# A change to a kernel

A Trainium2 kernel in Tile for eight cores. Each change is traced through the code before it is run; then its result is given, and at the end why.

## The inputs

From the reference program:

~~~python
kernel_name = 'mk_macaron_d1_jaxref_r8_1f7e15'
_drawn_inputs = setup_float32
def setup_float32(seed: int=0):
    np.random.seed(seed)
    _w = jnp.asarray
    def _L0_attn_setup():
        import jax, jax.numpy as jnp
        import numpy as np
        from math import log2, floor
        HEADS = 16
        DIM_HEAD = 64
        SCALE = DIM_HEAD ** (-0.5)
        def _get_slopes(heads):
            def pow2_slopes(n):
                start = 2 ** (-2 ** (-(log2(n) - 3)))
                return [start * start ** i for i in range(n)]
            if log2(heads).is_integer():
                return pow2_slopes(heads)
            c = 2 ** floor(log2(heads))
            return pow2_slopes(c) + pow2_slopes(2 * c)[0::2][:heads - c]
        key = jax.random.key(0)
        k1, k2, k3 = jax.random.split(key, 3)
        b, n, dim = (2, 256, 128)
        inner = HEADS * DIM_HEAD
        x = jax.random.normal(k1, (b, n, dim), dtype=jnp.float32)
        w_qkv = jax.random.normal(k2, (dim, 3 * inner), dtype=jnp.float32) * dim ** (-0.5)
        w_out = jax.random.normal(k3, (inner, dim), dtype=jnp.float32) * inner ** (-0.5)
        b_out = jnp.zeros((dim,), dtype=jnp.float32)
        return {'x': x, 'w_qkv': w_qkv, 'w_out': w_out, 'b_out': b_out}
    _L0_attn_in = _L0_attn_setup()
    def _L0_ffn_setup():
        import jax, jax.numpy as jnp
        import numpy as np
        import math
        BETA = 0.9
        THRESHOLD = 1.0
        NUM_STEPS = 5
        ALPHA = 2.0
        @jax.custom_vjp
        def spike_fn(u):
            return (u > 0).astype(u.dtype)
        def _spike_fwd(u):
            return (spike_fn(u), u)
        def _spike_bwd(u, g):
            s = jnp.pi / 2.0 * ALPHA * u
            return (g * (ALPHA / 2.0) / (1.0 + s * s),)
        spike_fn.defvjp(_spike_fwd, _spike_bwd)
        key = jax.random.key(0)
        k1, k2, k3 = jax.random.split(key, 3)
        n_embd = 128
        x = jax.random.normal(k1, (4, 256, n_embd), dtype=jnp.float32)
        W_fc = jax.random.normal(k2, (4 * n_embd, n_embd), dtype=jnp.float32) / math.sqrt(n_embd)
        W_proj = jax.random.normal(k3, (n_embd, 4 * n_embd), dtype=jnp.float32) / math.sqrt(4 * n_embd)
        return {'x': x, 'W_fc': W_fc, 'W_proj': W_proj}
    _L0_ffn_in = _L0_ffn_setup()
    _d = {'L0_attn_x': _L0_attn_in['x'], 'L0_attn_w_qkv': _L0_attn_in['w_qkv'], 'L0_attn_w_out': _L0_attn_in['w_out'], 'L0_attn_b_out': _L0_attn_in['b_out'], 'L0_ffn_W_fc': _L0_ffn_in['W_fc'], 'L0_ffn_W_proj': _L0_ffn_in['W_proj']}
    _x0 = _d['L0_attn_x']
    _d['L0_attn_x'] = jax.random.normal(jax.random.fold_in(jax.random.key(0), 1), (16, 512, 128), dtype=_x0.dtype)
    del _x0
    return _d
def setup_float32(seed=0):
    import zlib
    import numpy as np
    out = dict(_drawn_inputs(seed))
    spreads = {'L0_attn_b_out': (0.0, 0.1)}
    factors = {}
    for name, (base, spread) in spreads.items():
        noise = np.random.default_rng([zlib.crc32(name.encode()), seed]).standard_normal(out[name].shape)
        drawn = base * np.exp(spread * noise) if base else spread * noise
        out[name] = jnp.asarray(drawn.astype(out[name].dtype))
    for name, factor in factors.items():
        out[name] = (out[name] * factor).astype(out[name].dtype)
    return out
def setup_inputs():
    return {k: jnp.asarray(v).astype(jnp.bfloat16) for k, v in setup_float32(0).items()}
~~~

## The kernel

This version passes the check below. Parts that the changes do not touch are left out, as marked.

~~~python
import math
from contextlib import ExitStack
import numpy as np
import ml_dtypes
import concourse.bass as bass
import concourse.tile as tile
from concourse import mybir
BF = mybir.dt.bfloat16
F32 = mybir.dt.float32
OP = mybir.AluOpType
ACTF = mybir.ActivationFunctionType
NCORES = 8
H = 16
LIM0 = 1.0
DH = 64
D = 128
NTOK = 512
EPS = 1e-5
VW = 66
HV = 4
def input_shard_spec():
    return {"L0_attn_x": (("core_a", "core_b", "hbm"), None, None)}
def _slopes():
    start = 2.0 ** (-(2.0 ** -(math.log2(H) - 3)))
    return [start * start**i for i in range(H)]
def _spikes(y):
    mem, cnt, reset = 0.0, 0, 0.0
    for _ in range(5):
        reset = 1.0 if mem > 1.0 else 0.0
        mem = 0.9 * mem + y - reset
        cnt += 1 if mem > 1.0 else 0
    return cnt
def _lif_thresholds():
    ts = []
    for k in range(1, 6):
        lo, hi = 0.0, 3.0
        for _ in range(80):
            mid = 0.5 * (lo + hi)
            if _spikes(mid) >= k:
                hi = mid
            else:
                lo = mid
        ts.append(hi)
    return ts
def _alibi_weights():
    sl = np.array(_slopes())
    w = np.zeros((128, 4, H))
    jl = np.arange(128)[:, None]
    for jb in range(4):
        w[:, jb, :HV] = np.exp(sl[None, :HV] * (jl - 127) + 40.0)
        w[:, jb, HV:] = np.exp(sl[None, HV:] * (jb * 128 + jl - 511) + 40.0)
    return w
ENG = ("PE", "ACT", "DVE", "POOL")
UNITS = [(0, 0), (0, 1), (1, 0), (1, 1)]
ANY = ["m", "o", "s"]
MASK_DVE = False
SPLIT_A = [False, False, False, False]
FUSED_A = [False, False, False, False]
FUSED_C = [False, False, False, False]
SPLIT_C = [False, False, False, True]
RSTD_ACT = ["a00", "a00n", "a01", "a01n", "a10", "a11", "a10n", "a11n", "c00", "c01", "c10", "c11"]
MERGE_O = False
WARM = 6
SLOTS = {"m": 2, "o": 2, "s": 2, "x": 2, "p": 4, "h": 3, "r": 4, "t": 2}
XN_ACT = []
NORM2 = [[], [], [], []]
READY = {"x0": 2400.0, "x1": 3300.0, "wfc": 2950.0, "ident": 3100.0, "wpj": 3800.0, "wk": 4600.0, "wq": 5400.0, "alibi": 5600.0,
         "wv": 6300.0, **{f"warm{i}": 7000.0 + 650.0 * i for i in range(14)}, "cap": 6500.0, "wout": 7800.0}
SWITCH = 109.0
PRIO = None
PICK = None
class Buf:
    def __init__(self, pools, shape, dt):
        self.pools, self.shape, self.dt = pools, shape, dt
        self.left, self.pool, self.t = 0, None, None
class Op:
    __slots__ = ("alts", "reads", "writes", "bufs", "prio", "cp", "start", "eng", "n", "r")
    def __init__(self, alts, reads, writes, bufs, prio):
        self.alts, self.reads, self.writes, self.bufs, self.prio = alts, reads, writes, bufs, prio
        for b in bufs:
            b.left += 1
def _lat(src, dst):
    if src == dst:
        return {"PE": 0.0, "DVE": 125.0, "ACT": 140.0, "POOL": 100.0}[src]
    return 230.0 if src == "PE" else 190.0
def is_s(o):
    return o.writes[0][0] == "S" and "PE" in o.alts
def plan(ops, ready, slots, prio, pick):
    writer = {}
    for i, o in enumerate(ops):
        o.n, o.r = i, None
        for w in o.writes:
            writer[w] = o
    users = {}
    for o in ops:
        for r in o.reads:
            users.setdefault(r, []).append(o)
    need = {o.n: len({r for r in o.reads if r in writer}) for o in ops}
    topo = [o for o in ops if need[o.n] == 0]
    for o in topo:
        for v in [v for w in o.writes for v in users.get(w, ())]:
# ... lines 102 to 104 left out
    for o in reversed(topo):
        tail = 0.0
        for w in o.writes:
            for v in users.get(w, ()):
                tail = max(tail, v.cp + 150.0)
        o.cp = tail + min(c for c, _ in o.alts.values())
    for o in ops:
        o.prio = prio[o.n] if prio else 15000.0 * o.prio[1] - o.cp
        if pick and pick[o.n] >= 0:
            e = list(o.alts)[pick[o.n]]
            o.alts = {e: o.alts[e]}
    done = {k: (t, None) for k, t in ready.items()}
    missing = {o.n: len({r for r in o.reads if r not in done}) for o in ops}
    free = {e: 0.0 for e in ENG}
    avail = {p: [0.0] * n for p, n in slots.items()}
# ... lines 120 to 125 left out
    def rdy(o, e):
        if o.r is None:
            o.r = {q: max([done[k][0] + (_lat(done[k][1], q) if done[k][1] else 0.0) for k in o.reads], default=0.0) for q in o.alts}
        return o.r[e]
    n_done, last_s = 0, False
    while n_done < len(ops):
        nxt = float("inf")
        progress = False
        for e in ENG:
            if free[e] > t:
                nxt = min(nxt, free[e])
                continue
            first = None
            for o in pend + [None]:
                if e == "PE" and first is not None:
                    if o is None or o.prio > first.prio + 1500.0:
                        o = first
                    elif is_s(o) != last_s:
                        continue
                if o is None:
                    break
                if e not in o.alts:
                    continue
                r = rdy(o, e)
                if r > t:
                    nxt = min(nxt, r)
                    continue
                c = o.alts[e][0]
                better = False
                for e2, (c2, _) in o.alts.items():
                    if e2 != e and max(t, free[e2], rdy(o, e2)) + c2 < t + c - 1:
                        better = True
                if better:
                    continue
                need = [b for b in o.bufs if id(b) not in held]
                pick, ok = {}, True
                used = {}
                for b in need:
                    found = None
                    for p in b.pools:
                        cand = [s for s in range(len(avail[p])) if avail[p][s] <= t and (p, s) not in used]
                        if cand:
                            found = (p, cand[0])
                            break
                        for v in avail[p]:
                            if t < v < float("inf"):
                                nxt = min(nxt, v)
                    if not found:
                        ok = False
                        break
                    used[found] = 1
                    pick[id(b)] = found
                if not ok:
                    continue
                if e == "PE":
                    if first is None and is_s(o) != last_s:
                        first = o
                        continue
                    c += SWITCH if is_s(o) != last_s else 0.0
                    last_s = is_s(o)
# ... lines 186 to 197 left out
                for w in o.writes:
                    done[w] = (t + c, e)
                    for v in users.get(w, ()):
                        missing[v.n] -= 1
                pend = [q for q in pend if q is not o]
                new = {v.n: v for w in o.writes for v in users.get(w, ()) if missing[v.n] == 0 and not hasattr(v, "start")}
                pend = sorted(pend + [v for v in new.values() if v not in pend], key=lambda q: q.prio)
                out.append(o)
                n_done += 1
                progress = True
                nxt = min(nxt, free[e])
                break
        if not progress:
            if nxt == float("inf"):
                raise RuntimeError(f"stuck at {t}: {[(q.reads, q.writes, [b.pools for b in q.bufs], q.alts.keys()) for q in pend][:12]} {avail}")
            t = nxt
    return sorted(out, key=lambda o: (o.start, o.n)), max(free.values())
def kernel(tc, ins, outs):
    nc = tc.nc
    x, wqkv, wout = ins["L0_attn_x"], ins["L0_attn_w_qkv"], ins["L0_attn_w_out"]
    bout, wfc, wproj = ins["L0_attn_b_out"], ins["L0_ffn_W_fc"], ins["L0_ffn_W_proj"]
    out = outs[0]
    thr = _lif_thresholds()
    sl = _slopes()
    aw = _alibi_weights()
    ident_d = nc.inline_tensor(np.eye(128).astype(ml_dtypes.bfloat16), name="ident_c")
    dec = np.zeros((128, 3, HV))
    for d in range(3):
        for h in range(HV):
            dec[:, d, h] = np.exp(-128.0 * (d + 1) * sl[h])
    aw_d = nc.inline_tensor(np.concatenate([aw.reshape(128, 64), dec.reshape(128, 12)], axis=1).astype(np.float32), name="alibi_c")
    ii, jj = np.arange(NTOK)[:, None], np.arange(NTOK)[None, :]
    rel_np = np.where(jj <= ii, jj - ii, -1e30).astype(np.float32).reshape(4, 128, NTOK).transpose(1, 0, 2).reshape(128, -1)
    rel_d = nc.inline_tensor(np.ascontiguousarray(rel_np), name="rel_c")
    slp_d = nc.inline_tensor(np.tile(np.array(sl, np.float32), (128, 1)), name="slopes_c")
    cap_np = np.where(np.arange(128)[None, :] >= np.arange(128)[:, None], 3.0e38, 0.0)
    cap_d = nc.inline_tensor(np.tile(cap_np, (1, 2)).astype(ml_dtypes.bfloat16), name="cap_c")
    pid_groups = [list(range(NCORES))]
    units = UNITS
    last = units[-1]
    with (
        tc.sbuf_pool(name="const", bufs=1) as cp,
        tc.sbuf_pool(name="big", bufs=1) as bp,
        tc.sbuf_pool(name="safe", bufs=1) as sfp,
        ExitStack() as slot_pools,
    ):
        slot = {(p, i): slot_pools.enter_context((tc.psum_pool if p in "mos" else tc.sbuf_pool)(name=f"{p}{i}", bufs=1))
                for p, n in SLOTS.items() for i in range(n)}
        ps_m, ps_s = slot["m", 0], slot["s", 0]
        xs = bp.tile([128, 2, 2, 2, D], BF, name="xs")
        ident = cp.tile([128, 128], BF, name="ident")
        wfc_s = cp.tile([128, 4, D], BF, name="wfc_s")
        wpj_s = cp.tile([128, 512], BF, name="wpj_s")
        wqkv_s = cp.tile([128, 3072], BF, name="wqkv_s")
        alc = cp.tile([128, 76], F32, name="alc")
        cap = cp.tile([128, 2, 128], BF, name="cap")
        wout_s = cp.tile([128, 8, D], BF, name="wout_s")
        bias = cp.tile([1, D], BF, name="bias")
        row1 = cp.tile([1, 128], BF, name="row1")
        mhalf = cp.tile([128, 2], F32, name="mhalf")
        epsc = cp.tile([128, 2], F32, name="epsc")
        alibi = alc[:, 0:64].rearrange("p (a b) -> p a b", b=H)
        decay = alc[:, 64:76].rearrange("p (a b) -> p a b", b=HV)
        nc.scalar.preload_act_table_set("natural_log_exp_and_others")
        nc.sync.dma_start(out=xs[:, 0], in_=x[0].rearrange("(h p k) d -> p h k d", p=128, k=2))
        nc.sync.dma_start(out=wfc_s[:], in_=wfc.rearrange("(p k) d -> p k d", k=4))
        nc.sync.dma_start(out=ident[:], in_=ident_d[:, :])
        nc.sync.dma_start(out=xs[:, 1], in_=x[1].rearrange("(h p k) d -> p h k d", p=128, k=2))
        nc.sync.dma_start(out=wpj_s[:], in_=wproj[:, :])
        for i in (1, 0):
            nc.sync.dma_start(out=wqkv_s[:, i * 1024:(i + 1) * 1024], in_=wqkv[:, i * 1024:(i + 1) * 1024])
        nc.sync.dma_start(out=alc[:], in_=aw_d[:, :])
        nc.sync.dma_start(out=wqkv_s[:, 2048:3072], in_=wqkv[:, 2048:3072])
        if MASK_DVE:
            nc.sync.dma_start(out=cap[:].rearrange("p a b -> p (a b)"), in_=cap_d[:, :])
        nc.sync.dma_start(out=bias[:], in_=bout[:].unsqueeze(0))
        nc.sync.dma_start(out=wout_s[:], in_=wout.rearrange("(k p) d -> p k d", p=128))
        nc.gpsimd.memset(epsc[:, 0:1], EPS)
        nc.gpsimd.memset(epsc[:, 1:2], 100.0 * EPS)
        nc.gpsimd.memset(mhalf[:], -0.5)
        nc.gpsimd.memset(row1[:], 1.0)
        zero = cp.tile([128, 512], BF, name="zero")
        nc.vector.memset(zero[:], 0.0)
        warm = ps_s.tile([128, 512], F32, name="s0")
        for _ in range(WARM):
            nc.tensor.matmul(warm[:], zero[:, 0:128], zero[:], start=True, stop=True)
        wfcT = cp.tile([128, 4, 128], BF, name="wfcT")
        wpjT = cp.tile([128, 4, 128], BF, name="wpjT")
        QT = [bp.tile([128, 8, NTOK], BF, name=f"QT{b}") for b in range(2)]
        KT = [bp.tile([128, 8, NTOK], BF, name=f"KT{b}") for b in range(2)]
        VA = [bp.tile([128, 4, H, VW], BF, name=f"VA{b}") for b in range(2)]
        VX = [[bp.tile([128, 3 - jb, HV, VW], BF, name=f"VX{b}_{jb}") for jb in range(3)] for b in range(2)]
        def per_unit(shape, dt, name):
            return {u: bp.tile(shape, dt, name=f"{name}{u[0]}{u[1]}") for u in units}
        x0 = per_unit([128, 2, D], F32, "x0_")
        x1 = per_unit([128, 2, D], F32, "x1_")
        x2 = per_unit([128, 2, D], F32, "x2_")
        x3 = per_unit([128, 2, D], F32, "x3_")
        xT2 = per_unit([128, 256], BF, "xT2_")
        mine = per_unit([128, 2, D], BF, "mine")
        every = per_unit([128, 8, 2 * D], BF, "every")
        O = per_unit([128, 8, 2, 2, DH], BF, "O")
        RC = per_unit([128, 8, 2, 2, 2], F32, "RC")
        floor = cp.tile([128, 4, H], F32, name="floor")
        viol = cp.tile([128, 4, 2], F32, name="viol")
        fl = cp.tile([128, 4, 2], F32, name="fl")
        ones = cp.tile([128, 1], F32, name="ones")
        fl_mine = cp.tile([1, 8], F32, name="fl_mine")
        fl_every = cp.tile([1, 8, 8], F32, name="fl_every")
        fl_sum = cp.tile([1, 1], F32, name="fl_sum")
        fl_int = cp.tile([1, 1], mybir.dt.int32, name="fl_int")
# ... lines 309 to 312 left out
        def op(prio, alts, reads, writes, bufs=()):
            ops.append(Op(alts, list(reads), list(writes), list(bufs), prio))
        def tl(buf):
            if buf.t is None:
                buf.t = slot[buf.pool].tile(buf.shape, buf.dt, name=f"{buf.pool[0]}{buf.pool[1]}")
            return buf.t
        def copy_alts(fn, act, dve):
            return {"ACT": (act, lambda: fn(nc.scalar.copy)), "DVE": (dve, lambda: fn(nc.vector.tensor_copy))}
        def o_prep():
            for name, srcf, dst in (("wfcT", lambda k: wfc_s[:, k], wfcT), ("wpjT", lambda k: wpj_s[:].rearrange("d (p k) -> d k p", k=4)[:, k], wpjT)):
                pb = Buf(ANY, [128, 4, 128], BF)
                def tr(pb=pb, srcf=srcf):
                    for k in range(4):
                        nc.tensor.transpose(tl(pb)[:, k], srcf(k), ident[:])
                op(("A", 0), {"PE": (430, tr)}, [name[:3], "ident"], [name + "_p"], [pb])
                op(("A", 0), copy_alts(lambda c, pb=pb, dst=dst: c(out=dst[:], in_=tl(pb)[:]), 478, 598), [name + "_p"], [name], [pb])
            for b in range(2):
# ... lines 330 to 333 left out
        def o_warm():
            for i in range(14):
                wb = Buf(["s"], [128, 512], F32)
                op(("G", 0), {"PE": (265, lambda wb=wb: nc.tensor.matmul(tl(wb)[:], zero[:, 0:128], zero[:], start=True, stop=True))},
                   [f"warm{i}"], [f"warmed{i}"], [wb])
        def parts(split):
            return [(0, 1), (1, 2)] if split else [(0, 2)]
        def o_ln(pr, tag, src, eps_i, split, src_keys, dst, nat, pools, slow):
            for k0, k1 in parts(split):
                n = k1 - k0
                key = f"{tag}{k0}{k1}"
                bst, bmv, brs, bxn = (bp.tile(s, t, name=f"{nm}_{key}") for s, t, nm in (
                    ([128, n, 6], F32, "st"), ([128, n, 2], F32, "mv"), ([128, n], F32, "rs"), ([128, n, D], BF, "xn")))
                pb = Buf(pools, [128, n, 128], BF)
                def stats(k0=k0, k1=k1, bst=bst, bmv=bmv):
                    for k in range(k0, k1):
                        nc.vector.bn_stats(out=bst[:, k - k0], in_=src[:, k])
                    for k in range(k0, k1):
                        nc.vector.bn_aggr(out=bmv[:, k - k0], in_=bst[:, k - k0])
                def rstd_pool(bmv=bmv, brs=brs, n=n):
                    nc.gpsimd.tensor_scalar(out=brs[:], in0=bmv[:, :, 1], scalar1=EPS if eps_i == 0 else 100.0 * EPS, scalar2=None, op0=OP.add)
                    nc.gpsimd.tensor_tensor(out=brs[:], in0=brs[:], in1=mhalf[:, 0:n], op=OP.pow)
                def norm(e, k0=k0, k1=k1, bmv=bmv, brs=brs, bxn=bxn):
                    for k in range(k0, k1):
                        e.tensor_scalar(out=bxn[:, k - k0], in0=src[:, k], scalar1=bmv[:, k - k0, 0:1], scalar2=brs[:, k - k0:k - k0 + 1],
                                        op0=OP.subtract, op1=OP.mult)
                def tr(bxn=bxn, pb=pb, n=n):
                    for k in range(n):
                        nc.tensor.transpose(tl(pb)[:, k], bxn[:, k], ident[:])
                def ev(c, pb=pb, k0=k0, k1=k1):
                    if nat:
                        c(out=dst.rearrange("d (p k) -> d k p", k=2)[:, k0:k1], in_=tl(pb)[:])
                    else:
                        c(out=dst[:, k0 * 128:k1 * 128], in_=tl(pb)[:].rearrange("p a b -> p (a b)"))
                op(pr, {"DVE": (203 * n + 200, stats)}, src_keys(k0, k1), [key + "s"])
                def rstd_ln(bmv=bmv, brs=brs):
                    nc.scalar.activation(out=brs[:], in_=bmv[:, :, 1], func=ACTF.Ln, bias=epsc[:, eps_i:eps_i + 1])
                def rstd_exp(brs=brs):
                    nc.scalar.activation(out=brs[:], in_=brs[:], func=ACTF.Exp, scale=-0.5)
# ... lines 373 to 381 left out
                if tag in XN_ACT:
                    bnm = bp.tile([128, n], F32, name=f"nm_{key}")
                    def nm(bmv=bmv, brs=brs, bnm=bnm):
                        nc.vector.scalar_tensor_tensor(out=bnm[:], in0=bmv[:, :, 0], scalar=-1.0, in1=brs[:], op0=OP.mult, op1=OP.mult)
                    def norm_act(k0=k0, k1=k1, bnm=bnm, brs=brs, bxn=bxn):
                        for k in range(k0, k1):
                            nc.scalar.activation(out=bxn[:, k - k0], in_=src[:, k], func=ACTF.Identity, bias=bnm[:, k - k0:k - k0 + 1],
                                                 scale=brs[:, k - k0:k - k0 + 1])
# ... lines 390 to 392 left out
                op(pr, na, xr, [key + "x"])
                op(pr, {"PE": (20 + 55 * n, tr)}, [key + "x", "ident"], [key + "t"], [pb])
                op(pr, copy_alts(ev, 55 + 107 * n, 60 + (133 if nat else 75) * n), [key + "t"], [f"{tag}T{k}" for k in range(k0, k1)], [pb])
        def o_ffn(pr, tag, xT, resid, dst, split, rkeys, pools, fused):
            hB = Buf(["h"], [128, 4, 256], BF)
            for k0, k1 in parts(split):
# ... lines 399 to 401 left out
                for f0, f1 in fs:
                    key = f"{tag}h{k0}{f0}"
                    pb = Buf(pools, [128, f1 - f0, n * 128], F32)
                    def mm(pb=pb, f0=f0, f1=f1, c0=c0, c1=c1):
                        for f in range(f0, f1):
                            nc.tensor.matmul(tl(pb)[:, f - f0], wfcT[:, f], xT[:, c0:c1], start=True, stop=True)
                    def hv(f0=f0, f1=f1, c0=c0, c1=c1):
                        return tl(hB)[:, f0:f1, c0:c1]
                    op(pr, {"PE": (280, mm)}, [f"{tag}T{k}" for k in range(k0, k1)] + ["wfcT"], [key + "m"], [pb])
                    if fused:
                        op(pr, {"DVE": (600, lambda pb=pb, hv=hv: nc.vector.scalar_tensor_tensor(
# ... lines 413 to 420 left out
                def ym(yb=yb, k0=k0, k1=k1):
                    for k in range(k0, k1):
                        for f in range(4):
                            nc.tensor.matmul(tl(yb)[:, k - k0], tl(hB)[:, f, k * 128:(k + 1) * 128], wpjT[:, f], start=f == 0, stop=f == 3)
                key = f"{tag}y{k0}"
                op(pr, {"PE": (264 * n, ym)}, [f"{tag}h{k0}{f0}" for f0, _ in fs] + ["wpjT"], [key + "_0"], [yb, hB])
                for i, t in enumerate(thr):
                    def lif(i=i, t=t, yb=yb, k0=k0, k1=k1):
                        d = dst[:, k0:k1]
                        nc.vector.scalar_tensor_tensor(out=d, in0=tl(yb)[:], scalar=t, in1=resid[:, k0:k1] if i == 0 else d,
                                                       op0=OP.is_gt, op1=OP.add)
                    w = [f"{key}_{i + 1}"] + ([f"{tag}F{k}" for k in range(k0, k1)] if i == 4 else [])
                    op(pr, {"DVE": (70 + 133 * n, lif)}, [f"{key}_{i}"] + (rkeys(k0, k1) if i == 0 else []), w, [yb])
        def o_pre(u, split, pools, fused):
            b, half = u
            pr = ("A", units.index(u))
            t = f"a{b}{half}"
            xu = xs[:, b, half]
            op(pr, {"POOL": (812, lambda: nc.gpsimd.tensor_scalar(out=x0[u][:], in0=xu, scalar1=10.0, scalar2=None, op0=OP.mult)),
                    "ACT": (306, lambda: nc.scalar.mul(out=x0[u][:], in_=xu, mul=10.0))}, [f"x{b}"], [t + "x0"])
            xT = bp.tile([128, 256], BF, name="xT" + t)
            o_ln(pr, t, xu, 0, split, lambda k0, k1: [f"x{b}"], xT, False, pools, True)
            o_ffn(pr, t, xT, x0[u], x1[u], split, lambda k0, k1: [t + "x0"], pools, fused)
            o_ln(("N", pr[1]), t + "n", x1[u], 1, split, lambda k0, k1: [f"{t}F{k}" for k in range(k0, k1)], xT2[u][:], True, pools, True)
        def o_qkv(u, pools):
            b, half = u
            pr = ("Q", units.index(u))
            t = f"a{b}{half}n"
            xk = [t + "T0", t + "T1"]
            for g in range(4):
                for nm, w0, dst in (("q", 0, QT[b]), ("k", 1024, KT[b])):
                    pb = Buf(pools, [128, 2, 256], F32)
                    def mm(pb=pb, g=g, w0=w0):
                        for k in range(2):
                            p = 2 * g + k
                            nc.tensor.matmul(tl(pb)[:, k], wqkv_s[:, w0 + p * 128:w0 + (p + 1) * 128], xT2[u][:], start=True, stop=True)
                    key = f"{nm}{b}{half}{g}"
                    op(pr, {"PE": (263, mm)}, xk + ["w" + nm], [key + "p"], [pb])
                    op(pr, copy_alts(lambda c, pb=pb, dst=dst, g=g: c(out=dst[:, 2 * g:2 * g + 2, half * 256:half * 256 + 256], in_=tl(pb)[:]), 478, 598),
                       [key + "p"], [key], [pb])
                if g % 2 == 0:
                    prv = ("V", pr[1])
                    for k in range(2):
                        jb, vg = 2 * half + k, g // 2
                        pb = Buf(pools, [128, 8, DH], F32)
                        key = f"v{b}{jb}{vg}"
                        op(prv, {"PE": (263, lambda pb=pb, k=k, vg=vg: nc.tensor.matmul(
                            tl(pb)[:].rearrange("p a b -> p (a b)"), xT2[u][:, k * 128:(k + 1) * 128],
                            wqkv_s[:, 2048 + vg * 512:2048 + (vg + 1) * 512], start=True, stop=True))}, xk + ["wv"], [key + "p"], [pb])
                        op(prv, {"DVE": (605, lambda pb=pb, jb=jb, vg=vg: nc.vector.tensor_tensor(
                            out=VA[b][:, jb, 8 * vg:8 * vg + 8, 0:64], in0=tl(pb)[:],
                            in1=alibi[:, jb, 8 * vg:8 * vg + 8].unsqueeze(2).broadcast_to([128, 8, DH]), op=OP.mult))},
                           [key + "p", f"va64_{b}", f"va65_{b}"], [key], [pb])
                        if vg == 0:
                            for d in range(3 - jb):
                                def vx(e, d=d, jb=jb):
                                    e.tensor_tensor(out=VX[b][jb][:, d], in0=VA[b][:, jb, 0:HV, :],
                                                    in1=decay[:, d].unsqueeze(2).broadcast_to([128, HV, VW]), op=OP.mult)
                                op(prv, {"POOL": (585, lambda vx=vx: vx(nc.gpsimd)), "DVE": (340, lambda vx=vx: vx(nc.vector))} if jb + d >= 1 else
                                   {"DVE": (340, lambda vx=vx: vx(nc.vector)), "POOL": (585, lambda vx=vx: vx(nc.gpsimd))}, [key], [f"vx{b}{jb}{d}"])
        def pcol(half, jb, ib):
            if half == 0:
                return (0, {(0, 0): 0, (0, 1): 128, (1, 1): 256}[(jb, ib)])
            return {(3, 3): (0, 0), (0, 2): (0, 128), (0, 3): (0, 256), (2, 2): (1, 0), (2, 3): (1, 128),
                    (1, 2): (1, 256), (1, 3): (1, 384)}[(jb, ib)]
        def o_b(u):
            b, half = u
            pr = ("B", units.index(u))
            if half == 0:
                groups = [[(0, 0, 0, 256), (1, 256, 128, 256)]]
            else:
                groups = [[(3, 0, 384, 512), (0, 128, 256, 512)], [(2, 0, 256, 512), (1, 256, 256, 512)]]
            prev = []
            for p in range(8):
                pt = Buf(["p"], [128, 2, 2, 512], BF)
                for gi, grp in enumerate(groups):
                    n = sum(i1 - i0 for _, _, i0, i1 in grp)
                    sb = Buf(["s"], [128, 2, 512], F32)
                    def smm(sb=sb, grp=grp, p=p):
                        for jb, c, i0, i1 in grp:
                            for e in range(2):
                                nc.tensor.matmul(tl(sb)[:, e, c:c + i1 - i0], KT[b][64 * e:64 * e + 64, p, jb * 128:(jb + 1) * 128],
                                                 QT[b][64 * e:64 * e + 64, p, i0:i1], start=True, stop=True)
                    def ex(sb=sb, pt=pt, n=n, gi=gi):
                        nc.scalar.activation(out=tl(pt)[:, gi, :, 0:n], in_=tl(sb)[:, :, 0:n], func=ACTF.Exp, scale=DH ** -0.5)
                    def mask_pool(pt=pt, gi=gi):
                        for c in ([0, 256] if half == 0 else [0]):
                            v = tl(pt)[:, gi, :, c:c + 128]
                            nc.gpsimd.affine_select(out=v, in_=v, pattern=[[0, 2], [1, 128]], compare_op=OP.is_ge, fill=0.0, base=0,
                                                    channel_multiplier=-1)
                    def mask_dve(pt=pt, gi=gi):
                        for c in ([0, 256] if half == 0 else [0]):
                            v = tl(pt)[:, gi, :, c:c + 128]
                            nc.vector.tensor_tensor(out=v, in0=v, in1=cap[:], op=OP.min)
                    key = f"S{b}{half}{p}{gi}"
                    qk = [f"q{b}{half}{p // 2}", f"k{b}0{p // 2}"] + ([f"k{b}1{p // 2}"] if half else [])
                    op(pr, {"PE": (n / 1.95, smm)}, qk + prev, [key], [sb])
                    prev = [key]
                    op(pr, {"ACT": ((66 + 2 * n) / 1.2, ex)}, [key], [key + "e"], [sb, pt])
                    nm = 2 if half == 0 else 1
                    ma = {"POOL": (352 * nm, mask_pool)}
                    if MASK_DVE:
                        ma["DVE"] = (200 * nm, mask_dve)
                    op(pr, ma, [key + "e"] + (["cap"] if MASK_DVE else []), [key + "m"], [pt])
                j = p % 2 if MERGE_O else 0
                if j == 0:
                    ob = Buf(["o"], [128, 2, 512] if MERGE_O else [128, 1, 512], F32)
                masks = [f"S{b}{half}{p}{gi}m" for gi in range(len(groups))]
                vg = (2 * p) // 8
                def ov(ob=ob):
                    return tl(ob)[:, :, 0:4 * VW].rearrange("p j (k e c) -> p j k e c", k=2, e=2)
                for k in range(2):
                    ib = 2 * half + k
                    def av(k=k, ib=ib, p=p, ov=ov, pt=pt, j=j):
                        o5 = ov()
                        for e in range(2):
                            h = 2 * p + e
                            for jb in range(ib + 1):
                                gi, c = pcol(half, jb, ib)
                                d = ib - jb
                                rhs = VA[b][:, jb, h] if (h >= HV or d == 0) else VX[b][jb][:, d - 1, h]
                                nc.tensor.matmul(o5[:, j, k, e], tl(pt)[:, gi, e, c:c + 128], rhs, start=jb == 0, stop=jb == ib)
                    vk = [f"v{b}{jb}{vg}" for jb in range(ib + 1)]
                    if 2 * p < HV:
                        vk += [f"vx{b}{jb}{ib - jb - 1}" for jb in range(ib)]
                    op(pr, {"PE": (4 + 67 * (ib + 1), av)}, masks + vk, [f"AV{b}{half}{p}{k}"], [ob, pt])
                if MERGE_O and j == 0:
                    continue
                ps = [p - 1, p] if MERGE_O else [p]
                p0, n = ps[0], len(ps)
                avs = [f"AV{b}{half}{q}{k}" for q in ps for k in range(2)]
                outs_ = [f"O{b}{half}{q}" for q in ps]
                def rview(p0=p0, n=n):
                    return RC[u][:, p0:p0 + n]
                if p // len(ps) in NORM2[units.index(u)]:
                    raw = Buf(["x"], [128, n, 2, 2, VW], F32)
                    key = f"raw{b}{half}{p}"
                    def evac(ov=ov, raw=raw):
                        nc.scalar.copy(out=tl(raw)[:], in_=ov())
                    def rec(raw=raw, rview=rview):
                        nc.vector.reciprocal(out=rview(), in_=tl(raw)[:, :, :, :, 64:66])
                    def mul(raw=raw, rview=rview, p0=p0, n=n):
                        nc.gpsimd.tensor_tensor(out=O[u][:, p0:p0 + n], in0=tl(raw)[:, :, :, :, 0:64],
                                                in1=rview()[:, :, :, :, 0:1].broadcast_to([128, n, 2, 2, DH]), op=OP.mult)
# ... lines 565 to 567 left out
                else:
                    def rec(ov=ov, rview=rview):
                        nc.vector.reciprocal(out=rview(), in_=ov()[:, :, :, :, 64:66])
                    def mul(ov=ov, rview=rview, p0=p0, n=n):
                        nc.vector.tensor_tensor(out=O[u][:, p0:p0 + n], in0=ov()[:, :, :, :, 0:64],
                                                in1=rview()[:, :, :, :, 0:1].broadcast_to([128, n, 2, 2, DH]), op=OP.mult)
                    op(pr, {"DVE": (105 + 10 * n, rec)}, avs, [outs_[0] + "r"], [ob])
                    op(pr, {"DVE": (65 + 270 * n, mul)}, [outs_[0] + "r"], outs_, [ob])
            i = units.index(u)
            gt = bp.tile([128, 2, 8, 2], F32, name=f"gt{b}{half}")
            def guard_w():
                for k in range(2):
                    nc.gpsimd.tensor_tensor(out=gt[:, k], in0=RC[u][:, :, k, :, 0],
                                            in1=floor[:, 2 * half + k].rearrange("p (a b) -> p a b", b=2), op=OP.mult)
            def guard_r():
                nc.vector.tensor_reduce(out=viol[:, i, 0:1], in_=gt[:].rearrange("p a b c -> p (a b c)"), axis=mybir.AxisListType.X, op=OP.max)
                nc.vector.tensor_reduce(out=viol[:, i, 1:2], in_=RC[u][:].rearrange("p a b c f -> p (a b c) f")[:, :, 1],
                                        axis=mybir.AxisListType.X, op=OP.min)
# ... lines 586 to 588 left out
        def o_flag():
            def flags():
                nc.vector.tensor_scalar(out=fl[:, :, 0], in0=viol[:, :, 0], scalar1=LIM0, scalar2=None, op0=OP.is_gt)
                nc.vector.tensor_scalar(out=fl[:, :, 1], in0=viol[:, :, 1], scalar1=math.exp(-20.0), scalar2=None, op0=OP.is_lt)
            fb = Buf(ANY, [1, 8], F32)
            op(("G", 4), {"DVE": (200, flags)}, [f"guard{b}{h}" for b, h in units], ["flags"])
            op(("G", 4), {"PE": (100, lambda: nc.tensor.matmul(tl(fb)[:], ones[:], fl[:].rearrange("p a b -> p (a b)"), start=True, stop=True))},
               ["flags"], ["flp"], [fb])
            op(("G", 4), {"DVE": (70, lambda: nc.vector.tensor_copy(out=fl_mine[:], in_=tl(fb)[:]))}, ["flp"], ["flm"], [fb])
            def send():
                cc = main_cc["cc"]
                cc.remote_dma_broadcast_einops(fl_every[:], fl_mine[:], remote_sem=cc.sems[5], repeat="R p f -> S p R f")
                cc.wait_inc(cc.sems[5], 16, acquire=[fl_every[:]])
            op(("G", 4), {"POOL": (80, send)}, ["flm"], ["fls"])
        def o_c(u, tag, split, pools, fused, inc, slow):
            b, half = u
            pr = ("C", units.index(u))
            OB = Buf(["t"], [128, 8, 256], BF)
            zb = Buf(pools, [128, 2, D], F32)
            for g in range(4):
                pb = Buf(pools, [128, 2, 2, 128], BF)
                def tr(pb=pb, g=g):
                    for q in range(2):
                        for k in range(2):
                            nc.tensor.transpose(tl(pb)[:, q, k], O[u][:, 2 * g + q, k].rearrange("p a b -> p (a b)"), ident[:])
                op(pr, {"PE": (265, tr)}, [f"O{b}{half}{2 * g + q}" for q in range(2)], [f"{tag}o{g}p"], [pb])
                op(pr, copy_alts(lambda c, pb=pb, g=g: c(out=tl(OB)[:, 2 * g:2 * g + 2], in_=tl(pb)[:].rearrange("p a b c -> p a (b c)")), 478, 335),
                   [f"{tag}o{g}p"], [f"{tag}o{g}"], [pb, OB])
            def z(gs):
                if gs[0] == 0:
                    for k in range(2):
                        nc.tensor.matmul(tl(zb)[:, k], row1[:], bias[:], start=k == 0, stop=False, skip_group_check=True)
                for p in [2 * g + q for g in gs for q in range(2)]:
                    for k in range(2):
                        nc.tensor.matmul(tl(zb)[:, k], tl(OB)[:, p].rearrange("c (t k) -> c k t", k=2)[:, k], wout_s[:, p],
                                         start=False, stop=p == 7, skip_group_check=True)
            cuts = [[0, 1, 2], [3]] if inc else [[0, 1, 2, 3]]
            for i, gs in enumerate(cuts):
                op(pr, {"PE": (150 + 280 * len(gs), lambda gs=gs: z(gs))}, [f"{tag}o{g}" for g in gs] + ["wout"] + ([f"{tag}z{i - 1}"] if i else []),
                   [f"{tag}z{i}"], [zb, OB])
            zk = f"{tag}z{len(cuts) - 1}"
            for k0, k1 in parts(split):
                op(pr, {"DVE": (70 + 133 * (k1 - k0), lambda k0=k0, k1=k1: nc.vector.scalar_tensor_tensor(
                    out=x2[u][:, k0:k1], in0=tl(zb)[:, k0:k1], scalar=10.0, in1=x1[u][:, k0:k1], op0=OP.mult, op1=OP.add))},
                   [zk], [f"{tag}X{k}" for k in range(k0, k1)], [zb])
            xT = bp.tile([128, 256], BF, name="xT" + tag)
            o_ln(("D", pr[1]), tag, x2[u], 1, split, lambda k0, k1: [f"{tag}X{k}" for k in range(k0, k1)], xT, False, pools, slow)
            o_ffn(("D", pr[1]), tag, xT, x2[u], x3[u], split, lambda k0, k1: [f"{tag}X{k}" for k in range(k0, k1)], pools, fused)
            for k0, k1 in parts(split):
                def sc(k0=k0, k1=k1):
                    nc.scalar.mul(out=mine[u][:, k0:k1], in_=x3[u][:, k0:k1], mul=0.1)
                def sd(k0=k0, k1=k1):
                    nc.vector.tensor_scalar(out=mine[u][:, k0:k1], in0=x3[u][:, k0:k1], scalar1=0.1, scalar2=None, op0=OP.mult)
                op(pr, {"DVE": (65 + 65 * (k1 - k0), sd), "ACT": (95 + 107 * (k1 - k0), sc)}, [f"{tag}F{k}" for k in range(k0, k1)],
                   [f"{tag}M{k}" for k in range(k0, k1)])
            def exchange(cc, sems):
                n = 128 // len(sems)
                mv = mine[u][:].rearrange("p k d -> p (k d)")
                ov = out.rearrange("(r b) (h p k) d -> b h p r (k d)", b=2, h=2, k=2)[b, half]
                for i, sem in enumerate(sems):
                    cc.remote_dma_broadcast_einops(every[u][i * n:(i + 1) * n], mv[i * n:(i + 1) * n], remote_sem=sem, repeat="R p f -> S p R f")
                for i, sem in enumerate(sems):
                    cc.wait_inc(sem, 16, acquire=[every[u][i * n:(i + 1) * n]])
                return [(ov[i * n:(i + 1) * n], every[u][i * n:(i + 1) * n]) for i in range(len(sems))]
            def send():
                cc = main_cc["cc"]
                if cc is not None:
                    i = units.index(u)
                    sto = exchange(cc, cc.sems[0:2] if u == last else [cc.sems[2 + i]])
                else:
                    with tc.collective(replica_groups=pid_groups, shared_outs=[every[u][:]], sems=1) as cc:
                        sto = exchange(cc, cc.sems[0:1])
                for i, (o, e) in enumerate(sto):
                    (nc.scalar if i else nc.sync).dma_start(out=o, in_=e)
            op(pr, {"POOL": (80, send)}, [f"{tag}M{k}" for k in range(2)], [f"{tag}done"])
        def safe_path():
            rel = sfp.tile([128, 4, NTOK], F32, name="rel")
            slp = sfp.tile([128, 8, 2], F32, name="slp")
            nc.sync.dma_start(out=rel[:].rearrange("p a b -> p (a b)"), in_=rel_d[:, :])
            nc.sync.dma_start(out=slp[:].rearrange("p a b -> p (a b)"), in_=slp_d[:, :])
            for b in range(2):
                for jb in range(4):
                    for g in range(2):
                        pv = ps_m.tile([128, 8, DH], F32, name="m0")
                        nc.tensor.matmul(pv[:].rearrange("p a b -> p (a b)"), xT2[(b, jb // 2)][:, (jb % 2) * 128:(jb % 2 + 1) * 128],
                                         wqkv_s[:, 2048 + g * 512:2048 + (g + 1) * 512], start=True, stop=True)
                        nc.vector.tensor_copy(out=VA[b][:, jb, 8 * g:8 * g + 8, 0:64], in_=pv[:])
            for b in range(2):
                with tc.For_i(0, 8, 1) as p:
                    qs, ks = sfp.tile([128, NTOK], BF, name="qs"), sfp.tile([128, NTOK], BF, name="ks")
                    vs = sfp.tile([128, 4, 2, DH], BF, name="vs")
                    os_ = sfp.tile([128, 4, 2, DH], BF, name="os_")
                    nc.vector.tensor_copy(out=qs[:].unsqueeze(1), in_=QT[b][:, bass.ds(p, 1), :])
                    nc.vector.tensor_copy(out=ks[:].unsqueeze(1), in_=KT[b][:, bass.ds(p, 1), :])
                    for jb in range(4):
                        nc.vector.tensor_copy(out=vs[:, jb], in_=VA[b][:, jb, bass.ds(2 * p, 2), 0:64])
                    for e in range(2):
                        for ib in range(4):
                            n = (ib + 1) * 128
                            sp = ps_s.tile([128, NTOK], F32, name="s0")
                            nc.tensor.matmul(sp[:, 0:n], qs[64 * e:64 * e + 64, ib * 128:(ib + 1) * 128],
                                             ks[64 * e:64 * e + 64, 0:n], start=True, stop=True)
                            s = sfp.tile([128, NTOK], F32, name="s_safe")
                            mx = sfp.tile([128, 2], F32, name="mx")
                            pe = sfp.tile([128, NTOK], BF, name="p_safe")
# ... lines 694 to 701 left out
                            pt = ps_m.tile([128, 4, 128], BF, name="m0")
                            for jb in range(ib + 1):
                                nc.tensor.transpose(pt[:, jb], pe[:, jb * 128:(jb + 1) * 128], ident[:])
                            pts = sfp.tile([128, 4, 128], BF, name="pt_safe")
                            nc.vector.tensor_copy(out=pts[:, 0:ib + 1], in_=pt[:, 0:ib + 1])
                            o = slot["m", 1].tile([128, DH], F32, name="m1")
                            for jb in range(ib + 1):
                                nc.tensor.matmul(o[:], pts[:, jb], vs[:, jb, e], start=jb == 0, stop=jb == ib)
                            nc.vector.tensor_scalar(out=os_[:, ib, e], in0=o[:], scalar1=mx[:, 1:2], scalar2=None, op0=OP.mult)
                    for ib in range(4):
                        nc.vector.tensor_copy(out=O[(b, ib // 2)][:, bass.ds(p, 1), ib % 2].rearrange("q a b c -> q (a b) c"), in_=os_[:, ib])
            for u in units:
                ops.clear()
                turn = {}
                o_c(u, f"s{u[0]}{u[1]}", False, ["m"], False, False, False)
                for o in ops:
                    for bf in o.bufs:
# ... lines 719 to 724 left out
        o_warm()
        for i, u in enumerate(units):
            o_pre(u, SPLIT_A[i], ANY if i < 2 else ["m"], FUSED_A[i])
        for i, u in enumerate(units):
            o_qkv(u, ["m", "o"] if i == 0 else ["m"])
            o_b(u)
        for i, u in enumerate(units):
            o_c(u, f"c{u[0]}{u[1]}", SPLIT_C[i], ANY if u == last else ["m"], FUSED_C[i], u == last, True)
        o_flag()
        order, est = plan(ops, READY, SLOTS, PRIO, PICK)
        E_ = mybir.EngineType
        with tc.collective(replica_groups=pid_groups, shared_outs=[every[u][:] for u in units] + [fl_every[:]], sems=6) as cc:
            main_cc["cc"] = cc
            with tc.manual_schedule(engines={E_.PE, E_.Activation, E_.DVE, E_.Pool}):
# ... lines 739 to 747 left out
~~~

## The check

Each version is built for the chip and then run in the instruction-level simulator with its race detector on. The run must end, and the outputs must be finite and agree with the reference within bounds. A version can fail by a data race, a semaphore race, a deadlock, NaN or inf, wrong values, a read of memory that it has not written, or a refusal by the build. The simulator fills memory that was never written with NaN and refuses most reads of bytes that still belong to an earlier tile. Tile gives a tile its slot at its first write; tiles of one tag take their slots in the order in which the code first writes them, while other ready work may be reordered; a deadlock over slots is found when the kernel is built.

## Change 1, to the kernel above

~~~diff
--- before.py
+++ after.py
@@ -54,6 +54,7 @@
 UNITS = [(0, 0), (0, 1), (1, 0), (1, 1)]
 ANY = ["m", "o", "s"]
 MASK_DVE = False
+MASK_PE = [True, True, True, True]
 SPLIT_A = [False, False, False, False]
 FUSED_A = [False, False, False, False]
 FUSED_C = [False, False, False, False]
@@ -65,7 +66,7 @@
 XN_ACT = []
 NORM2 = [[], [], [], []]
 READY = {"x0": 2400.0, "x1": 3300.0, "wfc": 2950.0, "ident": 3100.0, "wpj": 3800.0, "wk": 4600.0, "wq": 5400.0, "alibi": 5600.0,
-         "wv": 6300.0, **{f"warm{i}": 7000.0 + 650.0 * i for i in range(14)}, "cap": 6500.0, "wout": 7800.0}
+         "wv": 6300.0, **{f"warm{i}": 7000.0 + 650.0 * i for i in range(14)}, "cap": 6500.0, "cmask": 6100.0, "wout": 7800.0}
 SWITCH = 109.0
 PRIO = None
 PICK = None
@@ -230,6 +231,13 @@
     rel_np = np.where(jj <= ii, jj - ii, -1e30).astype(np.float32).reshape(4, 128, NTOK).transpose(1, 0, 2).reshape(128, -1)
     rel_d = nc.inline_tensor(np.ascontiguousarray(rel_np), name="rel_c")
     slp_d = nc.inline_tensor(np.tile(np.array(sl, np.float32), (128, 1)), name="slopes_c")
+    cm_np = np.zeros((128, 192))
+    cm_np[:, 0:128] = np.eye(128)
+    cm_np[0, 0:128] = np.arange(128) >= 64
+    for g in range(2):
+        cm_np[64 * g:64 * g + 64, 128:192] = np.where(np.arange(64)[None, :] < np.arange(64)[:, None], -3.0e38, 0.0)
+    cm_np[0, 128:192] = -3.0e38
+    cm_d = nc.inline_tensor(cm_np.astype(ml_dtypes.bfloat16), name="cmask_c")
     cap_np = np.where(np.arange(128)[None, :] >= np.arange(128)[:, None], 3.0e38, 0.0)
     cap_d = nc.inline_tensor(np.tile(cap_np, (1, 2)).astype(ml_dtypes.bfloat16), name="cap_c")
     pid_groups = [list(range(NCORES))]
@@ -251,6 +259,7 @@
         wqkv_s = cp.tile([128, 3072], BF, name="wqkv_s")
         alc = cp.tile([128, 76], F32, name="alc")
         cap = cp.tile([128, 2, 128], BF, name="cap")
+        cmask = cp.tile([128, 192], BF, name="cmask")
         wout_s = cp.tile([128, 8, D], BF, name="wout_s")
         bias = cp.tile([1, D], BF, name="bias")
         row1 = cp.tile([1, 128], BF, name="row1")
@@ -267,6 +276,7 @@
         for i in (1, 0):
             nc.sync.dma_start(out=wqkv_s[:, i * 1024:(i + 1) * 1024], in_=wqkv[:, i * 1024:(i + 1) * 1024])
         nc.sync.dma_start(out=alc[:], in_=aw_d[:, :])
+        nc.sync.dma_start(out=cmask[:], in_=cm_d[:, :])
         nc.sync.dma_start(out=wqkv_s[:, 2048:3072], in_=wqkv[:, 2048:3072])
         if MASK_DVE:
             nc.sync.dma_start(out=cap[:].rearrange("p a b -> p (a b)"), in_=cap_d[:, :])
@@ -492,15 +502,24 @@
                 groups = [[(3, 0, 384, 512), (0, 128, 256, 512)], [(2, 0, 256, 512), (1, 256, 256, 512)]]
             prev = []
             for p in range(8):
+                pe_mask = MASK_PE[units.index(u)]
                 pt = Buf(["p"], [128, 2, 2, 512], BF)
                 for gi, grp in enumerate(groups):
                     n = sum(i1 - i0 for _, _, i0, i1 in grp)
                     sb = Buf(["s"], [128, 2, 512], F32)
-                    def smm(sb=sb, grp=grp, p=p):
+                    diag = [0, 256] if half == 0 else [0]
+                    def smm(sb=sb, grp=grp, p=p, diag=diag, pe_mask=pe_mask):
                         for jb, c, i0, i1 in grp:
                             for e in range(2):
                                 nc.tensor.matmul(tl(sb)[:, e, c:c + i1 - i0], KT[b][64 * e:64 * e + 64, p, jb * 128:(jb + 1) * 128],
-                                                 QT[b][64 * e:64 * e + 64, p, i0:i1], start=True, stop=True)
+                                                 QT[b][64 * e:64 * e + 64, p, i0:i1], start=True, stop=not pe_mask, skip_group_check=pe_mask)
+                        if pe_mask:
+                            for c in diag:
+                                for q in range(2):
+                                    for e in range(2):
+                                        g = e ^ q
+                                        nc.tensor.matmul(tl(sb)[:, e, c + 64 * g:c + 64 * g + 64], cmask[64 * g:64 * g + 64, 0:128],
+                                                         cmask[64 * g:64 * g + 64, 128:192], start=False, stop=True, skip_group_check=True)
                     def ex(sb=sb, pt=pt, n=n, gi=gi):
                         nc.scalar.activation(out=tl(pt)[:, gi, :, 0:n], in_=tl(sb)[:, :, 0:n], func=ACTF.Exp, scale=DH ** -0.5)
                     def mask_pool(pt=pt, gi=gi):
@@ -514,9 +533,11 @@
                             nc.vector.tensor_tensor(out=v, in0=v, in1=cap[:], op=OP.min)
                     key = f"S{b}{half}{p}{gi}"
                     qk = [f"q{b}{half}{p // 2}", f"k{b}0{p // 2}"] + ([f"k{b}1{p // 2}"] if half else [])
-                    op(pr, {"PE": (n / 1.95, smm)}, qk + prev, [key], [sb])
+                    op(pr, {"PE": (n / 1.95 + (56 * len(diag) if pe_mask else 0), smm)}, qk + prev + (["cmask"] if pe_mask else []), [key], [sb])
                     prev = [key]
-                    op(pr, {"ACT": ((66 + 2 * n) / 1.2, ex)}, [key], [key + "e"], [sb, pt])
+                    op(pr, {"ACT": ((66 + 2 * n) / 1.2, ex)}, [key], [key + "e"] + ([key + "m"] if pe_mask else []), [sb, pt])
+                    if pe_mask:
+                        continue
                     nm = 2 if half == 0 else 1
                     ma = {"POOL": (352 * nm, mask_pool)}
                     if MASK_DVE:
~~~

### Trace

1. Hunks in diff order.
 - `MASK_PE` is added, all four entries True.
 - `READY` gains "cmask": 6100.0, a planner time only.
 - `cm_np` [128,192] becomes inline DRAM tensor `cm_d` in bf16.
 - `cmask = cp.tile([128, 192], BF)` adds 384 bytes per partition of SBUF.
 - A DMA on `nc.sync` fills `cmask` between `alc` and the V part of `wqkv_s`.
 - `smm` changes `stop`, sets `skip_group_check`, and appends four mask matmuls per entry of `diag`, into the same `sb` (PSUM tag "s", [128,2,512] F32).
 - The score op gains 56 ns per diagonal and the read "cmask"; the ACT op also writes `key + "m"`; `continue` drops the Pool or DVE mask op.

2. Is `cmask` written before it is read? `nc.sync.dma_start(out=cmask[:], in_=cm_d[:, :])` writes all 128 rows and 192 columns, both sides bf16 and both [128,192]. The matmuls read columns 0:128 and 128:192. The DMA is traced before the ops are emitted, so the tile dependency supplies the wait. The growth is 384 bytes, too small to warrant a sum. This place closes.

3. Does the key graph still hold? `masks` holds `f"S{b}{half}{p}{gi}m"`. The ACT op now writes both `key + "e"` and `key + "m"`, with "m" having one writer and the `av` ops as users. `key + "e"` has no reader, which gives an empty user list. "cmask" is in `READY`, so `missing` excludes it. `is_s` looks at `o.writes[0][0] == "S"` with PE in `alts`, which is still true of the score op. Some `plan` lines are left out, but nothing printed demands a reader for every key.

4. What waits go with the removed mask? Formerly exp wrote `pt`, Pool rewrote `pt`, and `av` read it. Now ACT writes `pt` and PE reads the same tile, so the dependency is ACT to PE. The buffer counts for `pt` come from `bufs` at `Op` creation; the removed op no longer counts itself. `continue` skips only the rest of the `gi` body, which is the mask op. Nothing is lost here.

5. Is the mask arithmetic right? The score output has partition = key j and column = query i. For g=0 the rows are k=0..63 and the columns are queries 0..63. Keys j=1..63 get -3e38 where i < j. Row 0 has `np.arange(128) >= 64` as stationary and -3e38 everywhere as moving, so keys 64..127 are masked for all those queries and key 0 gets 0. For g=1 the rows k=64..127 are the identity on keys 64..127, and -3e38 falls where i' < k-64; keys below 64 get 0. Each output has at most one nonzero product. 3.0e38 is below the bf16 maximum, and 0 times it is 0, so no inf or NaN arises. As an addend the mask is right: exp of about -3.75e37 gives 0.

6. Are the operands legal? Both operands are bf16 in SBUF starting at partition 0 or 64, K=64, M=128, N=64, fp32 output. `sb` is 4096 bytes per partition, so e=0 is one bank and e=1 the next; columns c+64g..c+64g+63 reach at most 383. No write crosses a bank.

7. Does `start=False` add onto the score? Unit half 0, p=0, group [(0,0,0,256),(1,256,128,256)], bank e=0:
 - jb=0, c=0: `start=True`, writes columns 0..255 and sets their bits.
 - jb=1, c=256: `start=True`, writes columns 256..383.
 The Trainium skill, in "PSUM — Partial Sum Buffer", states that a matmul with the first flag clears the written-bits over the whole 2 KiB bank on the quadrants it touches. M=128 touches all four quadrants. So after jb=1 only columns 256..383 have set bits; columns 0..255 keep their data with bits clear.
 The mask at c=0, g=0, e=0 writes columns 0..63 with `start=False`. Its bits are clear, so it overwrites: the score is replaced with 0 or -3e38. At g=1 columns 64..127 go the same way. At c=256 the bits are set and the mask adds correctly. Bank e=1 has the same sequence.

8. Does half 1 escape? Group 0 is [(3,0,384,512),(0,128,256,512)]. jb=3 writes columns 0..127 with `start=True`, then jb=0 writes 128..383 with `start=True` and clears the bits of 0..127. `diag=[0]`, so the mask overwrites the jb=3 diagonal. Group 1 is [(2,0,256,512),(1,256,256,512)]: jb=2 writes 0..255, jb=1 clears them, and the mask overwrites columns 0..127. Last trip p=7 is identical. For every head and both batches, the diagonal blocks 0, 2 and 3 lose their scores; only block 1 is right.

9. What do those blocks yield? Allowed entries become exp(0)=1 instead of exp(q·k/8), and masked entries become 0. Both numerator and denominator stay finite. Queries in blocks 0, 2 and 3 treat their own block as equal scores. With normalised inputs and weights scaled by dim^-0.5, scaled scores have a spread near one. The steep-slope heads weigh mostly the nearby keys, so the attention result changes widely. `skip_group_check=True` mutes the group check, so no refusal would precede this.

10. Could the guard send the run to the safe path and hide it? `viol` compares `RC * floor` with `LIM0` and the reciprocal with exp(-20). A diagonal score of 0 gives a moderate denominator. The `floor` setup and flag branch are left out; nothing printed suggests a trip.

11. Is there a row-tile bank conflict? Bank e=0 gets g=0 (rows 0..63) at q=0 and g=1 (rows 64..127) at q=1. The Trainium skill, in the same PSUM page, warns that two row tiles writing one bank × quadrant at once raise a collision, and queue order alone does not separate them. The order is (e0,g0), (e1,g1), (e0,g1), (e1,g0): between the two writes into bank 0 stands a matmul on the later one's row tile. That staggers them by about one 64-column stream, without a semaphore. It is a possible conflict on the chip; whether the detector compares two matmuls of one in-order engine is not shown.

12. Weighing. The overwrite of steps 7 and 8 is certain on every schedule, since all the matmuls sit in one `smm` and start and complete in program order. The collision is possible only. All other places closed. The forecast is finite output that disagrees with the reference, with a bank conflict report as the lesser possibility.

Verdict before the run: it gives wrong values (chance of passing: 6 in 100).

### Result

The version failed with a data race.

~~~text
concourse.bass_interp.WorkerRaceCondition: Worker process crashed during simulation: 1 (exit code 1), 2 (exit code 1), 3 (exit code 1), 4 (exit code 1), 5 (exit code 1), 6 (exit code 1), 7 (exit code 1), 8 (exit code 1)
Worker 1 raised bass_rust.PsumBankConflict: PSUM bank conflict (core 0): PE WRITE(s0_571) and the earlier PE WRITE(s0_571) both use PSUM bank 4, partitions 0-31, and nothing orders them: the earlier instruction is PE instruction #194 and engine PE is only synchronized with PE instructions through #176. PSUM collision: two Tensor Engine matmuls from different row tiles (stationary operands at SBUF partitions 0 and 64, tiling mode 64x128) write the same PSUM bank quadrant (partitions 0-127 and 0-127) without ordering. The PE array runs different row tiles of one tiling mode concurrently; on trn2 [cut]
Prior Instruction I-576 :  PE Matmult out=[dt.float32@s0_571_set:[[1024, 128], [1, 64]]] in=[dt.bfloat16@cmask_173_set+128:[[192, 64], [1, 64]], dt.bfloat16@cmask_173_set:[[192, 64], [1, 128]]] start_tensor_calc=False stop_tensor_calc=True tile_size=(64, 128) tile_position=(0, 0) ldweights=False  layer=timed_kernel
Current Instruction I-578 :  PE Matmult out=[dt.float32@s0_571_set+64:[[1024, 128], [1, 64]]] in=[dt.bfloat16@cmask_173_set+12416:[[192, 64], [1, 64]], dt.bfloat16@cmask_173_set+12288:[[192, 64], [1, 128]]] start_tensor_calc=False stop_tensor_calc=True tile_size=(64, 128) tile_position=(64, 0) ldweights=False  layer=timed_kernel
Prior Instruction Traceback:
File "kernel.py", line 761, in kernel
o.alts[o.eng][1]()
File "kernel.py", line 521, in smm
nc.tensor.matmul(tl(sb)[:, e, c + 64 * g:c + 64 * g + 64], cmask[64 * g:64 * g + 64, 0:128],
~~~

## Trying a fix

Step 11 found it: I-576 and I-578 are its g=0 and g=1 masks at row tiles 0 and 64, both writing bank 4, #194 ordered only through #176. Each bank e needs both mask halves on row tile e. The overwrite of steps 7 and 8 needs one start per bank.

~~~diff
--- before.py
+++ after.py
@@ -232,11 +232,12 @@
     rel_d = nc.inline_tensor(np.ascontiguousarray(rel_np), name="rel_c")
     slp_d = nc.inline_tensor(np.tile(np.array(sl, np.float32), (128, 1)), name="slopes_c")
-    cm_np = np.zeros((128, 192))
-    cm_np[:, 0:128] = np.eye(128)
-    cm_np[0, 0:128] = np.arange(128) >= 64
-    for g in range(2):
-        cm_np[64 * g:64 * g + 64, 128:192] = np.where(np.arange(64)[None, :] < np.arange(64)[:, None], -3.0e38, 0.0)
-    cm_np[0, 128:192] = -3.0e38
-    cm_d = nc.inline_tensor(cm_np.astype(ml_dtypes.bfloat16), name="cmask_c")
+    cm_np = np.zeros((128, 2, 192))
+    for e in range(2):
+        for g in range(2):
+            cm_np[64 * e:64 * e + 64, g, 64 * g:64 * g + 64] = np.eye(64)
+            cm_np[64 * e:64 * e + 64, g, 128:192] = np.where(np.arange(64)[None, :] < np.arange(64)[:, None], -3.0e38, 0.0)
+        cm_np[64 * e, 0, 0:128] = np.arange(128) >= 64
+        cm_np[64 * e, 0, 128:192] = -3.0e38
+    cm_d = nc.inline_tensor(cm_np.reshape(128, 384).astype(ml_dtypes.bfloat16), name="cmask_c")
     cap_np = np.where(np.arange(128)[None, :] >= np.arange(128)[:, None], 3.0e38, 0.0)
     cap_d = nc.inline_tensor(np.tile(cap_np, (1, 2)).astype(ml_dtypes.bfloat16), name="cap_c")
@@ -260,5 +261,5 @@
         alc = cp.tile([128, 76], F32, name="alc")
         cap = cp.tile([128, 2, 128], BF, name="cap")
-        cmask = cp.tile([128, 192], BF, name="cmask")
+        cmask = cp.tile([128, 384], BF, name="cmask")
         wout_s = cp.tile([128, 8, D], BF, name="wout_s")
         bias = cp.tile([1, D], BF, name="bias")
@@ -513,12 +514,12 @@
                             for e in range(2):
                                 nc.tensor.matmul(tl(sb)[:, e, c:c + i1 - i0], KT[b][64 * e:64 * e + 64, p, jb * 128:(jb + 1) * 128],
-                                                 QT[b][64 * e:64 * e + 64, p, i0:i1], start=True, stop=not pe_mask, skip_group_check=pe_mask)
+                                                 QT[b][64 * e:64 * e + 64, p, i0:i1], start=c == 0 or not pe_mask,
+                                                 stop=not pe_mask, skip_group_check=pe_mask)
                         if pe_mask:
                             for c in diag:
-                                for q in range(2):
+                                for g in range(2):
                                     for e in range(2):
-                                        g = e ^ q
-                                        nc.tensor.matmul(tl(sb)[:, e, c + 64 * g:c + 64 * g + 64], cmask[64 * g:64 * g + 64, 0:128],
-                                                         cmask[64 * g:64 * g + 64, 128:192], start=False, stop=True, skip_group_check=True)
+                                        nc.tensor.matmul(tl(sb)[:, e, c + 64 * g:c + 64 * g + 64], cmask[64 * e:64 * e + 64, 192 * g:192 * g + 128],
+                                                         cmask[64 * e:64 * e + 64, 192 * g + 128:192 * g + 192], start=False, stop=True, skip_group_check=True)
                     def ex(sb=sb, pt=pt, n=n, gi=gi):
                         nc.scalar.activation(out=tl(pt)[:, gi, :, 0:n], in_=tl(sb)[:, :, 0:n], func=ACTF.Exp, scale=DH ** -0.5)
~~~

Scores and masks for bank e now all use row tile e, so queue order suffices. Every group begins at c=0; its start clears the bank once, the next block finds clear bits and overwrites, and masks add onto set bits. The constant grows by 384 bytes per partition, a small space risk. The magnitude 3.0e38 stays finite in bf16. A second check hidden by the first stop remains possible, but a pass is likely. Chance of passing: 87 in 100.

The patched version passed the check.

The run confirms that the bank conflict is gone and that the outputs agree with the reference; the patched version was not run on a chip. The patch cures the fault: `e` now picks both bank and row tile, with no added wait. All masks stay on PE, at 384 more bytes per partition. The changed `start=` also mends the overwrite, though no run tested that hunk or the row-tile hunk alone.

## Why change 1 failed

The rule is in the message and in the Trainium skill's "PSUM — Partial Sum Buffer": different row tiles of one tiling mode must not write one bank × quadrant without ordering. The score matmuls obey it because `e` chooses both the bank and `KT[b][64 * e:64 * e + 64, ...]`. On a chip the old pattern risks harm: the skill measured error 1004 for such unordered writes at four or more fp32 columns, and here there are 64.

The trace in hindsight. Step 11 found the exact pair but let it go as "a possible conflict on the chip", resting on a stagger of "about one 64-column stream". A stagger is not an ordering. The step itself recalled that queue order does not suffice across row tiles, and the check names a race detector. Step 12 then ranked the conflict below the value fault by the words "possible only", although a race stops the run before any output is compared.

Steps 7 and 8 hold by the skill's zero-region rule. No run shows the wrong values: the first version stopped at the conflict, and the patched version no longer has the overwrite. Its start follows `c == 0 or not pe_mask`, so the later score block writes over clear bits without clearing those of the first, and the late masks add.

To carry over. When matmuls that fill only part of the array's rows, such as K=64 here, are added to a PSUM tile, write down for each one the stationary operand's start partition beside the bank it writes. Two different row tiles of one tiling mode that write one bank × quadrant need a real ordering. Program order on PE does not give one, and neither did the one matmul of the same tiling mode that stood between them here.
